# A change to a kernel

A Trainium2 kernel in Tile. Each change is traced through the code before it is run; then its result is given, and at the end why.

## The inputs

From the reference program:

~~~python
kernel_name = 'mk_conv_preact_d4_conv_nchw128_c5f77c'
~~~

The reference program's inputs, by name, type and shape:

~~~text
x: float32 [8, 128, 56, 56]
L0_conv_W_qkv: float32 [128, 384]
L0_conv_b_qkv: float32 [384]
L0_conv_lepe_w: float32 [128, 1, 3, 3]
L0_conv_lepe_b: float32 [128]
L0_conv_W_o: float32 [128, 128]
L0_conv_b_o: float32 [128]
L1_conv_gamma: float32 [128]
L1_conv_beta: float32 [128]
L1_conv_w_in: float32 [256, 128]
L1_conv_b_in: float32 [256]
L1_conv_w_ih: float32 [512, 256]
L1_conv_b_ih: float32 [512]
L1_conv_w_hh: float32 [512, 512]
L1_conv_b_hh: float32 [512]
L1_conv_w_out: float32 [128, 512]
L1_conv_b_out: float32 [128]
L2_conv_w3: float32 [128, 128, 3, 3]
L2_conv_w1: float32 [128, 128]
L2_conv_b: float32 [128, 128]
L3_conv_w1: float32 [128, 128, 3, 3]
L3_conv_w2: float32 [128, 128, 3, 3]
L3_conv_gamma1: float32 [128]
L3_conv_beta1: float32 [128]
L3_conv_mean1: float32 [128]
L3_conv_var1: float32 [128]
L3_conv_gamma2: float32 [128]
L3_conv_beta2: float32 [128]
L3_conv_mean2: float32 [128]
L3_conv_var2: float32 [128]
~~~

## The kernel

This version passes the check below. Parts that the changes do not touch are left out, as marked.

~~~python
import itertools
from contextlib import ExitStack
import ml_dtypes
import numpy as np
import concourse.bass as bass
import concourse.tile as tile
from concourse import mybir
from concourse._compat import with_exitstack
F32 = mybir.dt.float32
I32 = mybir.dt.int32
BF16 = mybir.dt.bfloat16
U32 = mybir.dt.uint32
# ... lines 13 to 15 left out
PSUM = bass.MemoryType.PSUM
P = 128
B = 8
HW = 56
NPX = HW * HW
NW = 7
WS = 8
NWIN = NW * NW
WPX = WS * WS
BLK = NW * WPX
NBLK = NPX // BLK
TOPK = 4
QSCALE = 128.0 ** -0.5
RIN, RH = 256, 512
KI, KH = RIN // P, RH // P
PW = HW + 2
EPS = 1e-5
NCH = 17
TC = 186
LEAD = NCH * TC - NPX
WARM = 56
CL = P // 4
# ... lines 38 to 40 left out
def conv_stack_kernel(ctx: ExitStack, tc: tile.TileContext, a: dict, out: bass.AP):
    nc = tc.nc
    const = ctx.enter_context(tc.tile_pool(name="const", bufs=1))
    xpool = ctx.enter_context(tc.tile_pool(name="x", bufs=1))
    small = ctx.enter_context(tc.tile_pool(name="small", bufs=2))
    dram = ctx.enter_context(tc.tile_pool(name="dram", bufs=1, space=bass.MemoryType.DRAM))
    X = xpool.tile([P, B, NPX], F32, name="X")
    xkeep = dram.tile([B, P, NPX], F32, name="xkeep")
    def load_const(name, shape, pool=None):
        t = (pool or const).tile(shape, F32, name=f"c_{name}", tag=f"c_{name}")
        nc.scalar.dma_start(t, a[name])
        return t
    def load_x(b, lo, hi, engine):
        cols = slice(lo * BLK, hi * BLK)
        engine.dma_start(X[:, b, cols], a["x"][b][:, cols])
    for lo, hi in ((0, 2), (2, 4), (4, 6), (6, 7)):
# ... lines 57 to 63 stand in the diff
    nc.vector.memset(eps, EPS)
    def inv_std(var, n, name):
        sd = small.tile([P, n], F32, name=f"sd_{name}", tag=f"sd{n}")
        nc.scalar.activation(sd, var, AF.Sqrt, bias=eps)
        r = small.tile([P, n], F32, name=f"r_{name}", tag=f"r{n}")
        nc.vector.reciprocal(r, sd)
        return sd, r
    def channel_stats(b, mv, name):
        st = small.tile([P, NBLK, 6], F32, name=f"st_{name}", tag="st")
        for i in range(NBLK):
            nc.vector.bn_stats(st[:, i, :], X[:, b, i * BLK : (i + 1) * BLK])
        nc.vector.bn_aggr(mv, st.rearrange("p i s -> p (i s)"))
    def group_stats(mean, var, n, psum, tag, name):
        pm = psum.tile([P, n], F32, name=f"pm_{name}", tag=tag)
        nc.tensor.matmul(pm, gavg, mean, start=True, stop=True)
        gm = small.tile([P, n], F32, name=f"gm_{name}", tag=f"gm{n}")
        nc.vector.tensor_copy(gm, pm)
        d = small.tile([P, n], F32, name=f"d_{name}", tag=f"d{n}")
        nc.vector.tensor_sub(d, mean, gm)
        e = small.tile([P, n], F32, name=f"e_{name}", tag=f"e{n}")
        nc.vector.tensor_mul(e, d, d)
        nc.vector.tensor_add(e, e, var)
        pv = psum.tile([P, n], F32, name=f"pv_{name}", tag=tag)
        nc.tensor.matmul(pv, gavg, e, start=True, stop=True)
        return gm, d, pv
    def group_norm(b, psum, tag, name, mv=None):
        if mv is None:
            mv = small.tile([P, 2], F32, name=f"mv_{name}", tag="mv")
            channel_stats(b, mv, name)
        gm, _, pv = group_stats(mv[:, 0:1], mv[:, 1:2], 1, psum, tag, name)
        _, r = inv_std(pv, 1, name)
        return gm, r
    keep = ctx.enter_context(tc.tile_pool(name="keep", bufs=1))
    broken = keep.tile([1, 1], I32, name="broken")
    bg = keep.tile([P, KH], F32, name="bg")
    held = keep.tile([P, KH * (NCH - 1) * B // 16], F32, name="held")
    between = ExitStack()
    samp = between.enter_context(tc.tile_pool(name="samp", bufs=2))
    with ExitStack() as l0:
        c0 = l0.enter_context(tc.tile_pool(name="c0", bufs=1))
        strip = l0.enter_context(tc.tile_pool(name="strip", bufs=2))
        win = l0.enter_context(tc.tile_pool(name="win", bufs=2))
        ps_s = l0.enter_context(tc.tile_pool(name="ps_s", bufs=1, space=PSUM))
        ps_t = l0.enter_context(tc.tile_pool(name="ps_t", bufs=1, space=PSUM))
        def load(name, shape, src, engine, dtype=F32):
# ... lines 109 to 115 left out
        for lo, hi in ((0, 4), (4, 7)):
# ... lines 117 to 127 left out
        RING = 6
        ring = c0.tile([P, 4 * RING + 1, P], F32, name="ring", tag="ring")
# ... lines 130 to 145 left out
        qs, ks, selrs, v3s, lepes, os_, st1, norms = {}, {}, {}, {}, {}, {}, {}, {}
# ... lines 147 to 151 left out
        def psum(shape, name, dtype=F32):
            pool, tag = begun[-1] if begun else next(banks)
            return pool.tile(shape, dtype, name=name, tag=tag)
        def store(wait, engine, dst, src):
# ... lines 156 to 159 left out
        def measure(b):
            st = norms[b] = {}
            mv = small.tile([P, 2], F32, name=f"mv0_{b}", tag="mv0", bufs=3)
            stt = small.tile([P, NBLK, 6], F32, name=f"st0_{b}", tag="st0", bufs=3)
            def stats(i):
                nc.vector.bn_stats(stt[:, i, :], X[:, b, i * BLK : (i + 1) * BLK])
                if i == NBLK - 1:
                    nc.vector.bn_aggr(mv, stt.rearrange("p i s -> p (i s)"))
            def mean_mm():
                st["pm"] = psum([P, 1], f"pm0_{b}")
                nc.tensor.matmul(st["pm"], gavg, mv[:, 0:1], start=True, stop=True)
            def mean_end():
                st["gm"] = small.tile([P, 1], F32, name=f"gm0_{b}", tag="gm0", bufs=4)
                nc.vector.tensor_copy(st["gm"], st["pm"])
                d = small.tile([P, 1], F32, name=f"d0_{b}", tag="d0")
                nc.vector.tensor_sub(d, mv[:, 0:1], st["gm"])
                st["e"] = small.tile([P, 1], F32, name=f"e0_{b}", tag="e0")
                nc.vector.tensor_mul(st["e"], d, d)
                nc.vector.tensor_add(st["e"], st["e"], mv[:, 1:2])
            def var_mm():
                st["pv"] = psum([P, 1], f"pv0_{b}")
                nc.tensor.matmul(st["pv"], gavg, st["e"], start=True, stop=True)
            def first_root():
                sd = small.tile([P, 1], F32, name="sd0", tag="sd1")
# ... lines 184 to 191 left out
                nc.vector.tensor_scalar(v, st["pv"], EPS, None, ALU.add)
# ... lines 193 to 201 left out
        def preparation(b):
            st = norms.pop(b)
            xm = samp.tile([P, NWIN], F32, name=f"xm_{b}", tag="xm", bufs=1)
            first = samp.tile([P, NWIN, WPX], F32, name="vp_first", tag="kT") if b == 0 else None
            kT = samp.tile([P, NWIN, WPX], F32, name=f"kT_{b}", tag="kT")
            ks[b] = kT
            def normalise(i, scalar=False):
                dst = xw[:, i * NW : (i + 1) * NW, :].rearrange("p j (u v) -> p j u v", v=WS)
                src = X[:, b, i * BLK : (i + 1) * BLK].rearrange("p (u j v) -> p j u v", u=WS, v=WS)
# ... lines 211 to 213 left out
                    nc.vector.tensor_scalar(dst, src, st["gm"], st["r"], ALU.subtract, ALU.mult)
# ... lines 215 to 217 left out
            def normal(i):
                normalise(i)
                sums(i)
# ... lines 221 to 351 left out
                nc.vector.scalar_tensor_tensor(X[:, b, cols], st["py"], bo, X[:, b, cols], ALU.add, ALU.add)
# ... lines 353 to 361 left out
        ET = mybir.EngineType
        known = {}
        landed = [tc.alloc_semaphore(f"landed{k}") for k in range(RING)]
# ... lines 365 to 395 left out
        def fetch(p, last=None):
            for W, t in itertools.product((2 * p, 2 * p + 1), range(TOPK)):
# ... lines 398 to 408 left out
                dma.then_inc(landed[W % RING], 16)
                tc.no_tile_sem_insts.add(dma.ins.name)
# ... lines 411 to 463 left out
        def values(p):
            s_ = pairs[p]
            flat = ring.rearrange("p s c -> p (s c)")
            for W in (2 * p, 2 * p + 1):
                nc.tensor.wait_ge(landed[W % RING], 16 * (TOPK - W % 2) * (W // RING + 1))
            po = s_["po"] = psum([P, 2, 2, WPX], f"po_{p}")
            for o in range(2):
                for h in range(2):
                    for c in range(2):
                        for g in range(4):
# ... lines 474 to 478 left out
                            tc.declare_no_dep(mm.ins, group=f"rows{2 * p + o}", reason="waits on landed")
# ... lines 480 to 482 left out
            t = s_["turned"] = win.tile([P, 2, 4, CL], F32, name=f"turned_{p}", tag="turned", bufs=1)
# ... lines 484 to 516 left out
        def job(ready, due, get, scalar=False, size=ONE, name=None, behind=()):
# ... lines 518 to 523 left out
        order.enter_context(tc.manual_schedule(engines={ET.PE, ET.Activation, ET.DVE, ET.Pool}))
        def warm(n, cols):
            t = psum([P, cols], "warm")
            zeros = vrow[0].rearrange("p u v -> p (u v)")
            for _ in range(n):
                nc.tensor.matmul(t, zeros[:, :P], zeros[:, :cols], start=True, stop=True)
# ... lines 530 to 532 left out
        stats, mean, var = made[measure, 0] = measure(0)
# ... lines 534 to 540 left out
        _, keys, image, pixels, means, route, normalise, sums = made[preparation, 0] = preparation(0)
# ... lines 542 to 630 left out
        for lo, hi, n, f in sorted(loose, key=lambda t: t[0]):
# ... lines 632 to 652 left out
        at = 2 + KI
# ... lines 654 to 670 left out
        def rest():
# ... lines 672 to 715 left out
    def warm(n, psum, tag):
        t = psum.tile([P, P], F32, name="warm", tag=tag)
        for _ in range(n):
            nc.tensor.matmul(t, gavg, gavg, start=True, stop=True)
    with ExitStack() as l1:
        c1 = l1.enter_context(tc.tile_pool(name="c1", bufs=1))
        pre = ExitStack()
        ps_1 = pre.enter_context(tc.tile_pool(name="ps_1", bufs=1, space=PSUM))
        whh, wih, win_t, wout = weights
        at = np.cumsum([0] + [n for _, n in VECTORS])
        gamma, beta, bin_, bih, bhh, bout = (vecs[:, lo:hi] for lo, hi in zip(at, at[1:]))
        borders = pre.enter_context(ExitStack())
        borders.enter_context(tc.manual_schedule(engines={mybir.EngineType.PE}))
# ... lines 729 to 735 left out
        gm, d, pv = group_stats(mean, var, B, ps_1, "pa", "l1")
        warm(14, ps_1, "pa")
        sd, r = inv_std(pv, B, "l1")
# ... lines 739 to 755 left out
        nc.scalar.activation(root, sdb, AF.Tanh)
        nc.vector.tensor_mul(rb, rb, gamma)
        scl = keep.tile([P, B], F32, name="scl")
        nc.vector.tensor_scalar(scl, r, rb, None, ALU.mult)
        pre.close()
        fast = ExitStack()
        row = fast.enter_context(tc.tile_pool(name="row", bufs=2))
        ps_r = fast.enter_context(tc.tile_pool(name="ps_r", bufs=1, space=PSUM))
        ps_a = fast.enter_context(tc.tile_pool(name="ps_a", bufs=1, space=PSUM))
        NC = NCH * B
        blocks = wih.rearrange("p k (f i c) -> p k i f c", i=2, c=P)
        mixed = c1.tile([P, 4, KH // 2, P], F32, name="mixed")
        nc.gpsimd.tensor_tensor(mixed[:, 0], blocks[:, 0, 1], blocks[:, 1, 1], ALU.add)
        nc.gpsimd.tensor_tensor(mixed[:, 1], mixed[:, 0], blocks[:, 0, 0], ALU.subtract)
        nc.gpsimd.tensor_tensor(mixed[:, 2], blocks[:, 0, 0], blocks[:, 0, 1], ALU.subtract)
        nc.gpsimd.tensor_tensor(mixed[:, 3], blocks[:, 1, 0], mixed[:, 1], ALU.subtract)
        def pieces(t):
            c = 0 if t >= LEAD else 1
            at = c * TC + t - LEAD
# ... lines 775 to 786 stand in the diff
        def known(s):
            return s - TC if s >= TC else None
        seam = row.tile([P, KH, NCH - 1, B], F32, name="seam", bufs=1)
        def centred(s):
            xn = row.tile([P, 2, NCH, B], F32, name=f"xn_{s}", tag="xn")
            for t in range(2):
                c, src = pieces(pixel(s) + t)
                if c:
                    nc.gpsimd.memset(xn[:, t, :c], 0.0)
                nc.gpsimd.tensor_tensor(
                    xn[:, t, c:], src,
                    ctr.rearrange("p (o b) -> p o b", o=1).broadcast_to((P, NCH - c, B)), ALU.subtract,
                )
                nc.gpsimd.tensor_tensor(
                    xn[:, t, c:], xn[:, t, c:],
                    scl.rearrange("p (o b) -> p o b", o=1).broadcast_to((P, NCH - c, B)), ALU.mult,
                )
            return xn
        def shrunk(s, xn):
            inp = row.tile([P, KI, 2, NC], F32, name=f"inp_{s}", tag="inp")
# ... lines 807 to 836 left out
        def gathered(s, f, q, g):
            (p1, p2, p6), (p7, p5, p3), p4 = (q[0][:, k] for k in range(3)), (q[1][:, k] for k in range(3)), q[2][:, 0]
            lo, hi = bg[:, 2 * f : 2 * f + 1], bg[:, 2 * f + 1 : 2 * f + 2]
# ... lines 840 to 848 left out
        def gates(s):
            return [row.tile([P, KH, NC], F32, name=f"g_{s + t}", tag="g", bufs=6) for t in range(2)]
# ... lines 851 to 854 left out
        def step(s, g, prev, hs):
            ps = [ps_r.tile([P, 2, NC], F32, name=f"ps_{s}_{f}", tag=f"ps{f}") for f in range(2)]
            def mm(f, ks):
# ... lines 858 to 865 left out
            def end(f, n):
                v = row.tile([P, 2, NC], F32, name=f"v_{s}_{f}", tag=f"v{f}")
                for i in range(0, 2, n):
                    to = hs[f][:, s % 2, i : i + n].rearrange("p k c b -> p k (c b)")
# ... lines 870 to 873 left out
                    nc.scalar.activation(to, x, AF.Tanh)
            if prev:
                for f in range(2):
                    mm(f, (0, 1))
            for f in range(2):
                if prev:
                    mm(f, (2, 3))
                end(f, 2 if f or known(s) is None else 1)
        def outputs(s, hs):
            po = ps_a.tile([P, 2, NCH, B], F32, name=f"po_{s}", tag="po")
            def part(ks):
                for k in ks:
                    nc.tensor.matmul(po, wout[:, k, :], hs[k // 2][:, :, k % 2], start=(k == 0), stop=(k == KH - 1))
            def end():
                part((2, 3))
                for t in range(2):
                    c, dst = pieces(pixel(s) + t)
                    nc.vector.scalar_tensor_tensor(dst, po[:, t, c:], bout, dst, ALU.add, ALU.add)
            return [lambda: part((0, 1)), end]
        with tc.manual_schedule(engines={ET.PE, ET.Activation, ET.DVE, ET.Pool}):
# ... lines 894 to 900 stand in the diff
            d, g = differences(0, inp), gates(0)
            gathered(0, 0, products(0, 0, inp, d), g)
            for s in range(0, END, 2):
                hs = [row.tile([P, 2, 2, NCH, B], F32, name=f"hs{f}_{s}", tag=f"hs{f}", bufs=3) for f in range(2)]
                more = s + 2 < FRESH
                if s >= FRESH:
                    g = [recall(s), recall(s + 1)]
                if more:
                    ahead = shrunk(s + 2, xn)
                if todo:
                    todo.pop(0)()
# ... lines 912 to 920 left out
                step(s, g[0], prev, hs)
                if todo:
                    todo.pop(0)()
                if more:
                    gathered(s + 2, 0, products(s + 2, 0, inp, d), nxt)
                step(s + 1, g[1], hs, hs)
                if pixel(s) + 2 == LEAD and s >= WARM:
# ... lines 928 to 937 stand in the diff
                if s >= WARM:
                    todo = outputs(s, hs)
                if s + 2 == WARM:
                    first = [row.tile([P, 2, 2, NCH, B], F32, name=f"first{f}", tag=f"hs{f}", bufs=3) for f in range(2)]
                    for f in range(2):
                        nc.vector.tensor_copy(first[f][:, 1, :, 1:, :], hs[f][:, 1, :, : NCH - 1, :])
                        nc.gpsimd.memset(first[f][:, 1, :, 0, :], 0.0)
                        nc.gpsimd.tensor_copy(seam[:, 2 * f : 2 * f + 2], hs[f][:, 1, :, : NCH - 1, :])
# ... lines 946 to 955 stand in the diff
        nc.gpsimd.tensor_mul(seam, seam, seam)
        nc.gpsimd.tensor_scalar(seam, seam, SEAM * SEAM, None, ALU.is_le)
        part = seam.rearrange("p k c b -> p (k c b)")
        while part.shape[1] > held.shape[1]:
            half = part.shape[1] // 2
            out_ = part[:, :half] if half > held.shape[1] else held
            nc.gpsimd.tensor_tensor(out_, part[:, :half], part[:, half:], ALU.mult)
            part = out_
        nc.scalar.activation(root, prev[1][:, 1, 1, 0, 0:1], AF.Sqrt, bias=eps, scale=0.0)
        fast.close()
    between.close()
    def convolutions(held=None):
        with ExitStack() as l2:
            c2 = l2.enter_context(tc.tile_pool(name="c2", bufs=1))
            few = l2.enter_context(tc.tile_pool(name="few", bufs=2))
            ps_g = l2.enter_context(tc.tile_pool(name="ps_g", bufs=2, space=PSUM))
            def padded(pool, name, shape):
                p = pool.tile(shape, F32, name=name, tag=name)
                if len(shape) == 3:
                    nc.gpsimd.memset(p[:, 0:PW:PW - 1, :], 0.0)
                    nc.gpsimd.memset(p[:, :, 0:PW:PW - 1], 0.0)
                else:
                    nc.gpsimd.memset(p[:, :, 0:PW:PW - 1, :], 0.0)
                return p
# ... lines 980 to 994 stand in the diff
            bnv = few.tile([P, 2, 4], F32, name="bnv")
            for k in range(2):
                for v, n in enumerate(("gamma", "beta", "mean", "var")):
                    nc.sync.dma_start(
                        bnv[:, k, v : v + 1], a[f"L3_conv_{n}{k + 1}"].rearrange("(p o) -> p o", o=1)
# ... lines 1000 to 1073 stand in the diff
                nc.vector.scalar_tensor_tensor(
                    X[:, b, cols], pcs.pop(n).rearrange("p u v -> p (u v)"), bsum, X[:, b, cols], ALU.add, ALU.add
                )
            def transformed(name):
                w = pool2.tile([P, 9, P], F32, name=f"t_{name}", tag="t")
                nc.sync.dma_start(w, a[name])
                u = c2.tile([P, 3, 6, P], F32, name=f"u_{name}", tag=f"u_{name}")
# ... lines 1081 to 1083 left out
                def first():
                    dve.tensor_scalar(at[:, 0], g[:, 0], 0.25, None, ALU.mult)
                    dve.tensor_copy(at[:, 5], g[:, 2])
                return u, [
                    first,
# ... lines 1089 to 1091 left out
                    lambda: dve.scalar_tensor_tensor(at[:, 4], g[:, 2], 4.0, g[:, 0], ALU.mult, ALU.add),
                    lambda: dve.scalar_tensor_tensor(at[:, 3], g[:, 1], 2.0, at[:, 4], ALU.mult, ALU.add),
# ... lines 1094 to 1097 left out
            def batch_norms():
                for k, (sc, sh) in enumerate(bn):
                    ga, be, me, va = (bnv[:, k, v : v + 1] for v in range(4))
                    sd = few.tile([P, 1], F32, name=f"sdb{k}", tag="sdb")
# ... lines 1102 to 1117 left out
            mv3 = few.tile([P, B, 2], F32, name="mv3", bufs=1)
            st3 = few.tile([P, NBLK, 6], F32, name="st3", bufs=1)
            def stats3(b, i):
                nc.vector.bn_stats(st3[:, i, :], X[:, b, i * BLK : (i + 1) * BLK])
                if i == NBLK - 1:
                    nc.vector.bn_aggr(mv3[:, b, :], st3.rearrange("p i s -> p (i s)"))
# ... lines 1124 to 1127 left out
            def scales(gm, sd, lo, hi):
                r, off = rs[:, lo:hi], offs[:, lo:hi]
                nc.vector.reciprocal(r, sd)
                nc.vector.tensor_tensor(off, gm, r, ALU.mult)
                nc.vector.tensor_scalar(off, off, -1.0, None, ALU.mult)
                nc.vector.tensor_scalar(shs[:, lo:hi], off, bn[1][1], None, ALU.add)
# ... lines 1134 to 1138 left out
            def six(dst, src, func, bias, scale):
                rows = lambda t: t.rearrange("p k (r t) -> p k r t", t=H4)
                nc.scalar.activation(dst[:, 1:5], src, func, bias=bias, scale=scale)
                to, of = rows(dst), rows(src)
                nc.scalar.activation(to[:, 0, :, 1:], of[:, 3, :, : H4 - 1], func, bias=bias, scale=scale)
                nc.scalar.activation(to[:, 5, :, : H4 - 1], of[:, 0, :, 1:], func, bias=bias, scale=scale)
            def part3(k):
                return parts3[k % 2][:, :, : (CUT[k + 1] - CUT[k]) * H4]
            def normal3(b, k):
                cols = slice((CUT[k] - 1) * HW, (CUT[k + 1] - 1) * HW)
                six(part3(k), X[:, b, cols].rearrange("p (x k) -> p k x", k=4), AF.Identity,
# ... lines 1150 to 1211 stand in the diff
                    if (b, i) == (1, 4):
                        batch_norms()
                    if i == 0 and b in (1, 3):
                        weights.append(transformed(f"w{(b + 1) // 2}c_t"))
                    if 1 <= b <= 4 and i >= 3:
                        for f in weights[-1][1][i - 3 + 4 * ((b - 1) % 2) :][:1]:
                            f()
            (ua, _), (ub, _) = weights
            p2.close()
            c3 = l2.enter_context(tc.tile_pool(name="c3", bufs=1))
            blk = l2.enter_context(tc.tile_pool(name="blk", bufs=2))
            ps_w = l2.enter_context(tc.tile_pool(name="ps_w", bufs=6, space=PSUM))
            va = padded(c3, "va", [P, 6, PW, H4])
            vb = padded(c3, "vb", [P, 6, PW, H4])
# ... lines 1226 to 1252 left out
            def products(u, v, i, name):
                pc = []
                for pair in ((1, 3), (2, 4), (0, 5)):
                    bank = ps_w.tile([P, 2, 256], F32, name=f"{name}_{pair[0]}", tag="pw")[:, :, : RB * H4]
# ... lines 1257 to 1282 left out
            class Rest:
                def mean_mm(self):
                    self.pm = ps_g.tile([P, B - 1], F32, name="pm_rest", tag="pg")
                    nc.tensor.matmul(self.pm, gavg, mv3[:, 1:, 0], start=True, stop=True)
                def mean_end(self):
                    self.gm, self.e = (few.tile([P, B - 1], F32, name=f"{k}_rest", bufs=1) for k in "ge")
                    nc.vector.tensor_copy(self.gm, self.pm)
                    nc.vector.tensor_sub(self.e, mv3[:, 1:, 0], self.gm)
                    nc.vector.tensor_mul(self.e, self.e, self.e)
                    nc.vector.tensor_add(self.e, self.e, mv3[:, 1:, 1])
                def var_mm(self):
                    self.pv = ps_g.tile([P, B - 1], F32, name="pv_rest", tag="pg")
                    nc.tensor.matmul(self.pv, gavg, self.e, start=True, stop=True)
                def root(self):
                    sd = few.tile([P, B - 1], F32, name="sd_rest", bufs=1)
                    nc.scalar.activation(sd, self.pv, AF.Sqrt, bias=eps)
                    scales(self.gm, sd, 1, B)
# ... lines 1300 to 1306 left out
            def block(u, v, i, name, small=lambda: None, first=None):
# ... lines 1308 to 1311 left out
                if first:
                    settle(middle)
                    settle(waiting)
                    first()
# ... lines 1316 to 1318 left out
            def layer3(b, begin):
                more, rest = b + 1 < B, Rest()
                for i in range(NB):
                    name = f"pc3a_{b}_{i}"
                    small = {2: rest.mean_mm, 3: rest.var_mm}.get(i) if b == 0 else None
                    y = block(ua, va, i, name, small or (lambda: None), begin.get(i))
                    def relu(i=i, y=y, name=name):
                        mid = edges[i % 2]
                        six(mid, y, AF.Relu, bn[0][1], bn[0][0])
                        outer, inner, ends = column_sums(vb, 1 + i * RB, mid, name)
                        outer()
                        middle.append(inner)
# ... lines 1331 to 1337 stand in the diff
                        if i == 3:
                            behind.append(rest.root)
                for i in range(NB):
                    name = f"pc3b_{b}_{i}"
                    y = block(ub, vb, i, name)
                    def affine(i=i, y=y, name=name):
                        u = blk.tile([P, RB * H4, 4], F32, name=f"u_{name}", tag="u")
                        flat, cols = u.rearrange("p x k -> p (x k)"), slice(i * RB * HW, (i + 1) * RB * HW)
                        n = 1 if more or i + 1 < NB else 2
                        def part(h):
                            x = slice(h * (RB * H4 // n), (h + 1) * (RB * H4 // n))
                            nc.scalar.activation(
                                u[:, x], y[:, :, x].rearrange("p k x -> p x k"), AF.Identity,
                                bias=shs[:, b : b + 1], scale=bn[1][0],
                            )
                        def residual(h):
                            w = flat.shape[1] // n
                            f, x = flat[:, h * w : (h + 1) * w], X[:, b, cols][:, h * w : (h + 1) * w]
                            nc.vector.scalar_tensor_tensor(f, x, rs[:, b : b + 1], f, ALU.mult, ALU.add)
                            nc.vector.scalar_tensor_tensor(f, f, 0.0, x, ALU.max, ALU.add)
                            (nc.sync, nc.scalar)[h].dma_start(out[b][:, cols][:, h * w : (h + 1) * w], f)
                        for h in range(n):
                            part(h)
                            waiting.append(lambda h=h: residual(h))
                        if more:
# ... lines 1363 to 1365 left out
                            waiting.extend((inner, ends))
                    behind.append(affine)
            with ExitStack() as order:
                if held is not None:
                    order.enter_context(tc.manual_schedule(engines={ET.PE, ET.Activation, ET.DVE, ET.Pool}))
                for k in range(2):
                    outer, inner, ends = into_va("begin", k, nc.vector, True)
# ... lines 1373 to 1379 stand in the diff
                for fs in (behind, middle, waiting):
                    settle(fs)
    convolutions(held)
    flag = nc.values_load(broken[0:1, 0:1], min_val=0, max_val=1,
                          skip_runtime_bounds_check_because="the result of a comparison")
    with tc.If(flag > 0):
        for b in range(B):
            nc.sync.dma_start(X[:, b, :], xkeep[b])
        with ExitStack() as l1:
            c1 = l1.enter_context(tc.tile_pool(name="c1b", bufs=1))
            sequential_rnn(tc, a, X, c1, *rnn_weights(nc, c1, a), bine, bg, bout, ctr, scl)
# ... lines 1391 to 1401 left out
def sequential_rnn(tc, a, X, c1, win_t, wih, whh, wout, bine, bg, bout, ctr, scl):
    nc = tc.nc
    with ExitStack() as st:
        seq = st.enter_context(tc.tile_pool(name="seq", bufs=1))
        row = st.enter_context(tc.tile_pool(name="seqrow", bufs=2))
# ... lines 1407 to 1410 left out
def _sequential_rnn(tc, a, X, c1, row, ps_r, ps_h, ps_a, win_t, wih, whh, wout, bine, bg, bout, ctr, scl):
# ... lines 1412 to 1421 left out
    RB = HW * B
# ... lines 1423 to 1459 left out
    def outputs(off, h):
        u = next(uid)
        state = {}
        def mm(k):
# ... lines 1464 to 1472 left out
    def recur(i, between):
# ... lines 1474 to 1476 left out
        for t in range(HW):
            src, at = (hs[i], t - 1) if t else (hs[1 - i], HW - 1)
# ... lines 1479 to 1485 left out
            for f in range(2):
                part = row.tile([P, RH // 2], F32, name=f"part_{u}_{t}_{f}", tag=f"part{f}")
# ... lines 1488 to 1494 left out
            while todo and (len(between) - len(todo)) * every <= t:
                todo.pop(0)()
        for step in todo:
            step()
    def row_pair(off, last):
        recur(0, gate_inputs(off + HW, xg[1]))
        recur(1, outputs(off, hs[0]) + ([] if last else gate_inputs(off + 2 * HW, xg[0])))
        for step in outputs(off + HW, hs[1]):
# ... lines 1503 to 1505 left out
    npair = HW // 2
    with tc.For_i(0, npair - 1, 1) as i:
        row_pair(i * (2 * HW), False)
    row_pair((npair - 1) * 2 * HW, True)
ORDER = np.arange(P).reshape(CL, 4).T.reshape(P)
def _layouts(inputs):
    g = {k: np.asarray(v) for k, v in inputs.items()}
    ch = np.arange(P)
# ... lines 1514 to 1519 stand in the diff
        g["L0_conv_lepe_w"].reshape(4, CL, 3, 3).transpose(1, 3, 2, 0)
    )
    a = {
        "x": g["x"][:, ORDER].reshape(B, P, NPX),
        "lepe_d": lepe.reshape(3 * CL, 3, 4, CL),
        "w_in_t": g["L1_conv_w_in"].T[ORDER],
# ... lines 1526 to 1532 stand in the diff
        "ident": np.eye(P, dtype=ml_dtypes.bfloat16),
        "gavg": (ORDER[:, None] // 4 == ORDER[None, :] // 4).astype(one) / one(4),
        "hmask": (ch[:, None] // 16 % 2 == np.arange(2)[None, :]).astype(one),
        "hsum": (ch[:, None] % 32 == np.arange(B)[None, :]).astype(one),
        "m1": (~same).astype(one),
    }
    for name in ("b_qkv", "lepe_b"):
# ... lines 1540 to 1566 left out
~~~

## The check

Each version is built for the chip and then run in the instruction-level simulator with its race detector on. The run must end, and the outputs must be finite and agree with the reference within bounds. A version can fail by a data race, a semaphore race, a deadlock, NaN or inf, wrong values, a read of memory that it has not written, or a refusal by the build. The simulator fills memory that was never written with NaN and refuses most reads of bytes that still belong to an earlier tile. Tile gives a tile its slot at its first write; tiles of one tag take their slots in the order in which the code first writes them, while other ready work may be reordered; a deadlock over slots is found when the kernel is built.

## Change 1, to the kernel above

~~~diff
--- before.py
+++ after.py
@@ -57,7 +57,7 @@
         load_x(0, lo, hi, nc.sync)
     gavg = load_const("gavg", [P, P])
     mv1 = const.tile([P, B, 2], F32, name="mv1")
-    st2 = const.tile([P, 8, 6], F32, name="st2")
+    st2 = const.tile([P, B, 8, 6], F32, name="st2")
     root = const.tile([P, 1], F32, name="root")
     vecs = const.tile([P, 14], F32, name="vecs")
     eps = const.tile([P, 1], F32, name="eps")
@@ -775,12 +775,15 @@
             return c, X[:, :, at : at + (NCH - 1 - c) * TC + 1 : TC].rearrange("p b c -> p c b")
         CHUNK = 32
         cuts = list(range(0, TC, CHUNK)) + [TC]
-        own_, rest = X[:, 0, : TC - LEAD], X[:, 0, TC - LEAD :].rearrange("p (c t) -> p c t", t=TC)
-        tiles = [rest[:, :, lo:hi] for lo, hi in zip(cuts, cuts[1:])]
-        tiles.insert(-1, own_[:, : cuts[-2] - LEAD])
-        tiles.append(own_[:, cuts[-2] - LEAD :])
-        def stats(j):
-            nc.vector.bn_stats(st2[:, j, :], tiles[j])
+        SPANS = len(cuts) + 1
+        def stats(b, j):
+            own_, rest = X[:, b, : TC - LEAD], X[:, b, TC - LEAD :].rearrange("p (c t) -> p c t", t=TC)
+            if j in (SPANS - 3, SPANS - 1):
+                part = own_[:, : cuts[-2] - LEAD] if j == SPANS - 3 else own_[:, cuts[-2] - LEAD :]
+            else:
+                k = j - (j == SPANS - 2)
+                part = rest[:, :, cuts[k] : cuts[k + 1]]
+            nc.vector.bn_stats(st2[:, b, j, :], part)
         kept = dram.tile([WARM, P, KH, NCH, B], F32, name="kept")
         def pixel(s):
             return TC - WARM + s if s < WARM else s - WARM
@@ -894,7 +897,7 @@
             END = WARM + TC
             FRESH = TC
             prev, todo = None, []
-            done = cuts[1:-1]
+            done, known_ = cuts[1:-1], []
             xn = centred(0)
             inp = shrunk(0, xn)
             xn = centred(2)
@@ -928,10 +931,12 @@
                     for f in range(2):
                         nc.gpsimd.memset(hs[f][:, 1, :, 0, :], 0.0)
                 if done and s >= WARM and pixel(s) > done[0] + 1:
-                    stats(len(cuts) - 2 - len(done))
-                    if len(done) == 1:
-                        stats(len(cuts) - 2)
+                    spans = [len(cuts) - 2 - len(done)] + [SPANS - 3] * (len(done) == 1)
+                    known_.extend((b, j) for b in range(B) for j in spans)
                     done.pop(0)
+                for b, j in known_[: 1 if len(done) else 2]:
+                    stats(b, j)
+                del known_[: 1 if len(done) else 2]
                 prev = hs
                 if more:
                     g = nxt
@@ -946,10 +951,9 @@
                     prev = first
             for part in todo:
                 part()
-            assert not done and len(tiles) <= 8
-            for j in range(len(tiles) - 2, len(tiles)):
-                stats(j)
-        known = st2[:, : len(tiles), :]
+            assert not done and not known_ and SPANS == 8
+            for j in range(SPANS - 2, SPANS):
+                stats(0, j)
         for f in range(2):
             part = seam[:, 2 * f : 2 * f + 2]
             nc.gpsimd.tensor_sub(part, prev[f][:, 1, :, : NCH - 1, :], part)
@@ -980,15 +984,14 @@
             pad3 = padded(c2, "pad3", [P, PW, PW])
             p2 = ExitStack()
             pool2 = p2.enter_context(tc.tile_pool(name="pool2", bufs=1))
-            ps_c = p2.enter_context(tc.tile_pool(name="ps_c", bufs=4, space=PSUM))
+            ps_c = p2.enter_context(tc.tile_pool(name="ps_c", bufs=6, space=PSUM))
+            turned = [padded(pool2, f"turned{j}", [P, PW, PW]) for j in range(3)]
             pads = [pad3, padded(pool2, "pad2", [P, PW, PW])]
-            g3 = pool2.tile([3 * CL, 4, PW * PW], F32, name="g3")
-            w3 = pool2.tile([3 * CL, 3, 4, CL], F32, name="w3")
+            w1, m1, wm = (pool2.tile([P, P], F32, name=n) for n in ("w1", "m1", "wm"))
+            for t, n in ((w1, "w1_t"), (m1, "m1"), (wm, "w3_m")):
+                nc.sync.dma_start(t, a[n])
+            w3 = pool2.tile([P, 2, 4, CL], F32, name="w3")
             nc.sync.dma_start(w3, a["w3_c"])
-            w1 = pool2.tile([P, P], F32, name="w1")
-            nc.sync.dma_start(w1, a["w1_t"])
-            m1 = pool2.tile([P, P], F32, name="m1")
-            nc.sync.dma_start(m1, a["m1"])
             bmat = pool2.tile([P, P], F32, name="bmat")
             nc.sync.dma_start(bmat, a["L2_conv_b"])
             bsum = few.tile([P, 1], F32, name="bsum")
@@ -1000,74 +1003,113 @@
                     )
             bns = few.tile([P, 2, 2], F32, name="bns")
             bn = [(bns[:, k, 0:1], bns[:, k, 1:2]) for k in range(2)]
-            rows3 = g3.rearrange("p r (u v) -> p r u v", v=PW)
-            CH = (0, 10, 18, 34, 50, PW)
-            class Norm:
-                def __init__(self, b, name, st=None):
-                    self.b, self.name = b, name
-                    self.mv = few.tile([P, 2], F32, name=f"mv_{name}", tag="mv2", bufs=3)
-                    self.st = few.tile([P, NBLK, 6], F32, name=f"st_{name}", tag="st2") if st is None else st
-                    self.known = st is not None
-                def stats(self, i):
-                    if not self.known:
-                        nc.vector.bn_stats(self.st[:, i, :], X[:, self.b, i * BLK : (i + 1) * BLK])
-                    if i == NBLK - 1:
-                        nc.vector.bn_aggr(self.mv, self.st.rearrange("p i s -> p (i s)"))
+            gm2, rs2, of2 = (few.tile([P, B], F32, name=n, bufs=1) for n in ("gm2", "rs2", "of2"))
+            class Groups:
+                def __init__(self, mv, gm, name):
+                    self.mv, self.gm, self.name, self.n = mv, gm, name, mv.shape[1]
+                def small(self, kind):
+                    return few.tile([P, self.n], F32, name=f"{kind}_{self.name}", tag=f"{kind}_{self.name}", bufs=1)
                 def mean_mm(self):
-                    self.pm = ps_g.tile([P, 1], F32, name=f"pm_{self.name}", tag="pg")
-                    nc.tensor.matmul(self.pm, gavg, self.mv[:, 0:1], start=True, stop=True)
+                    self.pm = ps_g.tile([P, self.n], F32, name=f"pm_{self.name}", tag="pg")
+                    nc.tensor.matmul(self.pm, gavg, self.mv[:, :, 0], start=True, stop=True)
                 def mean_end(self):
-                    self.gm = few.tile([P, 1], F32, name=f"gm_{self.name}", tag="gm2")
                     nc.vector.tensor_copy(self.gm, self.pm)
-                    self.e = few.tile([P, 1], F32, name=f"e_{self.name}", tag="e2")
-                    nc.vector.tensor_sub(self.e, self.mv[:, 0:1], self.gm)
+                    self.e = self.small("e")
+                    nc.vector.tensor_sub(self.e, self.mv[:, :, 0], self.gm)
                     nc.vector.tensor_mul(self.e, self.e, self.e)
-                    nc.vector.tensor_add(self.e, self.e, self.mv[:, 1:2])
+                    nc.vector.tensor_add(self.e, self.e, self.mv[:, :, 1])
                 def var_mm(self):
-                    self.pv = ps_g.tile([P, 1], F32, name=f"pv_{self.name}", tag="pg")
+                    self.pv = ps_g.tile([P, self.n], F32, name=f"pv_{self.name}", tag="pg")
                     nc.tensor.matmul(self.pv, gavg, self.e, start=True, stop=True)
                 def root(self):
-                    self.sd = few.tile([P, 1], F32, name=f"sd_{self.name}", tag="sd2")
+                    self.sd = self.small("sd")
                     nc.scalar.activation(self.sd, self.pv, AF.Sqrt, bias=eps)
+            class Norms(Groups):
+                def __init__(self, lo, hi):
+                    self.lo, self.hi = lo, hi
+                    mv = few.tile([P, hi - lo, 2], F32, name=f"mv_l2_{lo}", tag=f"mv_l2_{lo}", bufs=1)
+                    super().__init__(mv, gm2[:, lo:hi], f"l2_{lo}")
+                def stats(self, b):
+                    if held is None:
+                        st = few.tile([P, NBLK, 6], F32, name=f"st_l2_{b}", tag="st2")
+                        for i in range(NBLK):
+                            nc.vector.bn_stats(st[:, i, :], X[:, b, i * BLK : (i + 1) * BLK])
+                    else:
+                        st = st2[:, b]
+                        for j in range(SPANS - 2, SPANS) if b else ():
+                            stats(b, j)
+                    nc.vector.bn_aggr(self.mv[:, b - self.lo], st.rearrange("p i s -> p (i s)"))
                 def invert(self):
-                    self.r = few.tile([P, 1], F32, name=f"r_{self.name}", tag="r2")
-                    nc.vector.reciprocal(self.r, self.sd)
-                def normal(self, cs):
-                    if cs[0] == 0:
-                        self.invert()
-                    lo, hi = max(CH[cs[0]], 1), min(CH[cs[-1] + 1], PW - 1)
-                    nc.vector.tensor_scalar(
-                        pads[self.b % 2][:, lo:hi, 1 : 1 + HW],
-                        X[:, self.b, (lo - 1) * HW : (hi - 1) * HW].rearrange("p (u v) -> p u v", v=HW),
-                        self.gm, self.r, ALU.subtract, ALU.mult,
-                    )
-            def spread(b, c):
-                flat = pads[b % 2].rearrange("p u v -> p (u v)")
-                lo, hi = CH[c] * PW, CH[c + 1] * PW
-                for r in range(4):
-                    for k in range(3):
-                        n = hi - lo - k
-                        dst = g3[k * CL : (k + 1) * CL, r, lo : lo + n]
-                        src = flat[r * CL : (r + 1) * CL, lo + k : lo + k + n]
-                        if r == k:
-                            nc.scalar.copy(dst, src)
-                        else:
-                            (nc.sync, nc.gpsimd)[(r + k) % 2].dma_start(dst, src)
+                    at = slice(self.lo, self.hi)
+                    nc.vector.reciprocal(rs2[:, at], self.sd)
+                    nc.vector.scalar_tensor_tensor(of2[:, at], self.gm, -1.0, rs2[:, at], ALU.mult, ALU.mult)
+            CHUNKS = ((0, 18), (18, 34), (34, 50), (50, PW))
+            BEGIN = ((0, 10), (10, 18), *CHUNKS[1:])
+            def inside(b, rows):
+                lo, hi = max(rows[0], 1), min(rows[1], PW - 1)
+                return lo, hi, X[:, b, (lo - 1) * HW : (hi - 1) * HW].rearrange("p (u v) -> p u v", v=HW)
+            def plain(b, rows, scalar=True):
+                lo, hi, x = inside(b, rows)
+                dst = pads[b % 2][:, lo:hi, 1 : 1 + HW]
+                if scalar:
+                    nc.scalar.activation(dst, x, AF.Identity, bias=of2[:, b : b + 1], scale=rs2[:, b : b + 1])
+                else:
+                    nc.vector.tensor_scalar(dst, x, gm2[:, b : b + 1], rs2[:, b : b + 1], ALU.subtract, ALU.mult)
+            def swapped(b, rows, h):
+                lo, hi, x = inside(b, rows)
+                to, of = slice(64 * h, 64 * h + 64), slice(64 - 64 * h, 128 - 64 * h)
+                nc.scalar.activation(
+                    turned[1][to, lo:hi, 1 : 1 + HW], x[of], AF.Identity,
+                    bias=of2[of, b : b + 1], scale=rs2[of, b : b + 1],
+                )
+            def shifted2(b, rows, k, direct=False):
+                lo, hi, x = inside(b, rows)
+                for j in (0, 2):
+                    c = (k + 1 + j) % 4
+                    to, of = slice(k * CL, (k + 1) * CL), slice(c * CL, (c + 1) * CL)
+                    if direct:
+                        nc.vector.tensor_scalar(
+                            turned[j][to, lo:hi, 1 : 1 + HW], x[of],
+                            gm2[of, b : b + 1], rs2[of, b : b + 1], ALU.subtract, ALU.mult,
+                        )
+                    else:
+                        (nc.sync, nc.gpsimd)[j // 2].dma_start(
+                            turned[j][to, rows[0] : rows[1], :], pads[b % 2][of, rows[0] : rows[1], :]
+                        )
             pcs = {}
-            def within(n):
-                i = n % NBLK
-                pcs[n] = ps_c.tile([P, WS, HW], F32, name=f"pc2_{n}", tag="pc")
-                for dy in range(3):
-                    for r in range(4):
-                        nc.tensor.matmul(
-                            pcs[n][r * CL : (r + 1) * CL], w3[:, dy, r, :],
-                            rows3[:, r, i * WS + dy : i * WS + dy + WS, :HW], start=(dy == 0), stop=False,
-                        )
-            def between(n):
-                b, i = divmod(n, NBLK)
-                nc.tensor.matmul(
-                    pcs[n], w1, pads[b % 2][:, 1 + i * WS : 1 + (i + 1) * WS, 1 : 1 + HW], start=False, stop=True
-                )
+            RING = [(y, x) for y in range(3) for x in range(3) if (y, x) != (1, 1)]
+            ROWS, left = 4, {}
+            DONE = [(4 * k + 2) // 3 for k in range(ROWS)]
+            def taps(t):
+                for s in range(3 * t, 3 * t + 3):
+                    for k in range(ROWS):
+                        n, part = divmod(s - 4 * k, 3)
+                        if not 0 <= n < B * NBLK:
+                            continue
+                        b, i = divmod(n, NBLK)
+                        if part == k == 0:
+                            pcs[n] = ps_c.tile([P, WS, HW], F32, name=f"pc2_{n}", tag="pc")
+                        own = slice(k * CL, (k + 1) * CL)
+                        for c in range(4):
+                            if part == 0:
+                                w, src, y, x = w1[own, c * CL : (c + 1) * CL], pads[b % 2], 1, 1
+                            else:
+                                w, (y, x) = w3[own, part - 1, c, :], RING[2 * k + part - 1]
+                                src = pads[b % 2] if c == k else turned[(c - k - 1) % 4]
+                            mm = nc.tensor.matmul(
+                                pcs[n][c * CL : (c + 1) * CL], w,
+                                src[own, i * WS + y : (i + 1) * WS + y, x : x + HW],
+                                start=(k == 0 and part == 0), stop=(k == ROWS - 1 and part == 2),
+                                skip_group_check=True,
+                            )
+                            if k and part == c == 0:
+                                tc.add_manual_dep(
+                                    mm.ins, left.pop((k - 1, n)).name,
+                                    mybir.DependencyInfo(mybir.DependencyClass.Sync, mybir.DependencyReason.DATA),
+                                    reason="another row tile adds to the bank",
+                                )
+                        if part == 2 and k < ROWS - 1:
+                            left[k, n] = mm.ins
             def add(n):
                 b, i = divmod(n, NBLK)
                 cols = slice(i * BLK, (i + 1) * BLK)
@@ -1150,62 +1192,85 @@
                     offs[:, b : b + 1], rs[:, b : b + 1])
             ET = mybir.EngineType
             weights, verdict = [], None
-            norms = [Norm(0, "l2_0", known if held is not None else None), Norm(1, "l2_1")]
+            first, second, others = Norms(0, 1), Norms(1, 2), Norms(2, B)
+            few3 = Groups(mv3[:, 0:1, :], few.tile([P, 1], F32, name="gm3", bufs=1), "l3_0")
+            LAST = B * NBLK - 4
             with ExitStack() as order:
                 if held is not None:
                     order.enter_context(tc.manual_schedule(engines={ET.PE, ET.Activation, ET.DVE, ET.Pool}))
-                for i in range(NBLK):
-                    norms[0].stats(i)
+                first.stats(0)
                 warm(8, ps_g, "pg")
-                norms[0].mean_mm()
-                norms[0].mean_end()
-                norms[0].var_mm()
+                first.mean_mm()
+                first.mean_end()
+                first.var_mm()
                 warm(26, ps_g, "pg")
-                norms[1].stats(0)
-                norms[0].root()
-                for c in range(5):
-                    norms[0].normal([c])
-                    spread(0, c)
                 nc.vector.tensor_mul(w1, w1, m1)
+                nc.vector.tensor_mul(m1, wm, m1)
+                nc.vector.tensor_sub(wm, wm, m1)
+                nc.vector.tensor_add(w1, w1, wm)
+                first.root()
+                first.invert()
+                for n, rows in enumerate(BEGIN):
+                    plain(0, rows, False)
+                    swapped(0, rows, 0)
+                    if n < 2:
+                        shifted2(0, rows, 0, True)
+                    swapped(0, rows, 1)
                 nc.vector.tensor_reduce(bsum, bmat, AX.X, ALU.add)
-                for i in range(1, NBLK):
-                    norms[1].stats(i)
-                for n in range(B * NBLK):
-                    b, i = divmod(n, NBLK)
-                    if i == 0 and b + 2 <= B:
-                        norms.append(Norm((b + 2) % B, f"l2_{b + 2}"))
-                    then = norms[b + 1]
-                    within(n)
-                    if i == 1:
-                        then.mean_mm()
-                        then.mean_end()
-                    if i == 2:
-                        then.var_mm()
-                        then.root()
-                    if n % 2:
-                        between(n - 1)
-                        between(n)
-                        add(n - 1)
+                starts = (0, 1, 2, 4, 6)
+                for _, n, k in sorted((starts[n] + k, n, k) for n in range(5) for k in range(4)):
+                    if n > 1 or k:
+                        shifted2(0, BEGIN[n], k)
+                second.stats(1)
+                for t in range(B * NBLK + ROWS):
+                    b, i = divmod(t, NBLK)
+                    taps(t)
+                    if t == 0:
+                        second.mean_mm()
+                        second.mean_end()
+                    if t == 1:
+                        second.var_mm()
+                        second.root()
+                        second.invert()
+                    if t < 6:
+                        others.stats(2 + t)
+                    if t == 6:
+                        others.mean_mm()
+                        others.mean_end()
+                    if t == 7:
+                        others.var_mm()
+                        others.root()
+                        others.invert()
+                    n = t - ROWS
+                    if n >= 0:
                         add(n)
-                    if i == 3 and b + 1 < B:
-                        then.normal([0, 1])
-                        then.normal([2])
-                        then.normal([3, 4])
-                    if b + 1 == B and i == 2:
+                    if 0 < n <= LAST:
+                        stats3(*divmod(n - 1, NBLK))
+                    for to in (b, b + 1):
+                        if not 1 <= to < B:
+                            continue
+                        at = t - NBLK * (to - 1)
+                        if 2 <= at <= 5:
+                            plain(to, CHUNKS[at - 2])
+                        for rows, i0, free in zip(CHUNKS, (0, 2, 4, 6), (2, 4, 6, 6)):
+                            for h in range(2):
+                                if at == free + DONE[2 * h + 1]:
+                                    swapped(to, rows, h)
+                            if at - free in DONE:
+                                shifted2(to, rows, DONE.index(at - free))
+                    if (b, i) == (B - 2, 3):
+                        few3.mean_mm()
+                        few3.mean_end()
+                    if (b, i) == (B - 2, 4):
+                        few3.var_mm()
+                        few3.root()
+                        scales(few3.gm, few3.sd, 0, 1)
+                    if (b, i) == (B - 1, 3):
                         for part in parts3:
                             nc.gpsimd.memset(part[:, 0, 0 :: H4], 0.0)
                             nc.gpsimd.memset(part[:, 5, H4 - 1 :: H4], 0.0)
-                    if b + 1 == B and i == 3:
-                        scales(then.gm, then.sd, 0, 1)
-                    if b + 1 == B and i in (4, 5):
+                    if b == B - 1 and i in (4, 5):
                         normal3(0, i - 4)
-                    if b + 1 < B:
-                        for c in {3: (0, 1), 4: (2,), 6: (3, 4)}.get(i, ()):
-                            spread(b + 1, c)
-                    if b + 2 <= B:
-                        norms[b + 2].stats(i)
-                    if b >= 2 and n + 1 < B * NBLK:
-                        stats3(b - 1, i)
                     if held is not None and b == 1 and i in (3, 5):
                         verdict = verdict or judge()
                         verdict[i == 5]()
@@ -1331,7 +1396,7 @@
                         waiting.append(ends)
                     behind.append(relu)
                     if b == 0:
-                        for k in {0: range(4), 1: range(4, NBLK)}.get(i, ()):
+                        for k in {0: range(LAST % NBLK, NBLK)}.get(i, ()):
                             stats3(B - 1, k)
                         if i == 2:
                             rest.mean_end()
@@ -1373,7 +1438,6 @@
                     for f in (inner, outer, ends):
                         f()
                     normal3(0, k + 2)
-                stats3(B - 2, NBLK - 1)
                 begin = {k - 2: lambda k=k: [f() for f in into_va("begin", k)] for k in (2, 3)}
                 for b in range(B):
                     layer3(b, {} if b else begin)
@@ -1514,6 +1578,7 @@
     one = np.float32
     same = ORDER[:, None] % 4 == ORDER[None, :] % 4
     conv = lambda w: w[ORDER][:, ORDER].transpose(1, 2, 3, 0).reshape(P, 9, P)
+    ring = [n for n in range(9) if n != 4]
     w3 = conv(g["L2_conv_w3"]).reshape(4, CL, 3, 3, 4, CL)
     lepe = np.zeros((3, CL, 3, 4, CL), one)
     lepe[:, np.arange(CL), :, :, np.arange(CL)] = (
@@ -1526,7 +1591,9 @@
         "w_ih_t": g["L1_conv_w_ih"].T,
         "w_hh_t": g["L1_conv_w_hh"].T,
         "w_out_t": g["L1_conv_w_out"].T[:, ORDER],
-        "w3_c": np.stack([w3[r, :, :, :, r, :] for r in range(4)]).transpose(3, 1, 2, 0, 4).reshape(3 * CL, 3, 4, CL),
+        "w3_c": np.stack([w3[r, :, :, :, r, :] for r in range(4)]).reshape(4, CL, 9, CL)[:, :, ring]
+        .reshape(4, CL, 4, 2, CL).transpose(2, 1, 3, 0, 4).reshape(P, 2, 4, CL),
+        "w3_m": conv(g["L2_conv_w3"])[:, 4],
         "w1_t": g["L2_conv_w1"].T[ORDER][:, ORDER],
         "w1c_t": conv(g["L3_conv_w1"]),
         "w2c_t": conv(g["L3_conv_w2"]),
~~~

### Trace

1. Hunks in order.
   - `st2` grows to [P, 8, 8, 6].
   - `stats(b, j)` replaces `tiles`.
   - A queue `known_` spreads all eight images' bn_stats over the recurrence.
   - The tail calls only `stats(0, j)`.
   - In `convolutions`, `ps_c` goes from 4 to 6 banks. `g3` is replaced by three `turned` images, `w3` is repacked, and `wm` is new.
   - `Norm` is replaced by `Groups`/`Norms` with `gm2`, `rs2`, `of2`.
   - `spread`, `within` and `between` are replaced by `plain`, `swapped`, `shifted2` and `taps`, with a manual dependency.
   - The main loop is rewritten for 60 trips, and the `stats3` bookkeeping moves.
   - Host layouts add `ring` and `w3_m`.

2. Spans. LEAD = 17*186-3136 = 26, so `own_` has 160 columns and `rest` is 16*186 = 2976. `cuts` is 0,32,...,160,186 (7 entries), so SPANS = 8. j 0..4 take rest spans 0..4, j=5 takes own[:134], j=6 gives k=5 (160..186), and j=7 takes own[134:]. This is the old order, and the counts sum to 3136.

3. Does `known_` drain, and only after the outputs are final? A span joins at pixel(s) = cut+2. The outputs of s-2 were popped from `todo` earlier in the same trip, so pixels up to cut+1 are written. Eight entries drain one per trip over 16 trips. The last trigger is pixel 162, s=218: 16 entries at two per trip need 8 trips, and s=218..240 gives 12. `assert not done and not known_ and SPANS == 8` holds.

4. Who writes `st2[:, b, 6:8]` for b>0? `for j in range(SPANS - 2, SPANS) if b else ():` parses as a conditional iterable, so `Norms.stats` writes them just before `bn_aggr`. The bare `stats` inside the method skips class scope and reaches the enclosing function's last definition, `def stats(b, j)`. Images 1..7 have unmodified X then: `add` starts at t=4 on image 0 and reaches image 1 at t=11, while `others.stats` ends at t=5.

5. Weights. ORDER[p] = 4*(p%32)+p//32, so `same` means the same 32-partition block. `w1` becomes w1*m1 + (wm - wm*m1), which is the cross-block 1x1 plus the in-block centre tap. `w3_c` lands as (k, in, 2, group, out) with taps ring[2k], ring[2k+1], matching `RING[2 * k + part - 1]`. For c != k, `turned[(c-k-1)%4]` at row block k must hold group c. `shifted2` puts c=(k+1+j)%4 there for j=0,2, and `swapped` puts group k+2 for j=1. All eight off-centre taps and the centre are covered once.

6. Banks: 6 of `ps_c` plus 2 of `ps_g` fill 8. Window n opens at s=3n; row 3 ends at s=3n+14, that is trip n+4, where `add(n)` follows. The slot of n is reused by n+6, two trips after that add. The last value, 3*55+14 = 179, is the last s of 60 trips.

7. Do two row tiles write one bank together? The Trainium skill's PSUM page says different row tiles may not write the same bank at the same time and that software must order them. Row k begins n at 3n+4k; row k-1 ended at 3n+4k-2. The first matmul of row k takes `left.pop((k - 1, n))`, the last matmul of the previous row, with class Sync. Per the skill, matmuls start and complete in program order, so holding c=0 holds the later ones and the named matmul covers its predecessors. The edge runs from the later instruction to the earlier name, the same direction as `issue_after`'s edges. At one s the rows touch different n: s=12 gives 4,2,1,0. The bank is protected.

8. Flags: `start` is set only for k=0, part 0, once per c. Each clears its own 32-partition quadrant, so later rows accumulate. Operands sit at 32k, outputs at 32c, and N=448 fits a bank.

9. Are `turned` rows overwritten too soon or filled too late? Row k finishes window i at offset i+DONE[k], DONE=(0,2,3,4). Windows read rows 8i..8i+9, so chunks (0,18),(18,34),(34,50),(50,58) are last read by windows 2,4,6,6, which equals `free`. Writes come after `taps(t)` at free+DONE[k]. `swapped` waits for DONE[1]=2 for rows 0,1 and DONE[3]=4 for rows 2,3. The latest write is offset 10; the next image's first reads of chunks 2 and 3 are at 11 and 13, and of chunk 0 at 7 against writes from 2 to 6. Chunk 1 is written at 4..8, and window 2 reads it from 9. `swapped` reads X of `to` by offset 10, while `add` changes that image from 11. The order is right.

10. `pads[to % 2]` belonged to image to-2. Row 3 reads its chunks 0..3 last at offsets -1,1,3,3 relative to 7(to-1); `plain` writes at 2,3,4,5. `shifted2` of chunk 0 at offset 2 follows `plain` in the same trip; the others come later. For image 0, BEGIN covers rows 0..57. k=0 of its first two pieces is direct, and the sorted loop issues the rest before `taps(0)`.

11. First reads of scales: `second.invert` at t=1 precedes `plain(1)` at t=2. `others.invert` at t=7 precedes `plain(2)` at t=9. `of2` = -gm*r feeds Identity correctly. In the direct form, x and its scalars share one start quadrant, so VectorE sees no mixed input quadrants.

12. Layer 3 statistics: trips give indices 0..51 (n<=52), and `range(LAST % NBLK, NBLK)` = 3..6 of image 7 gives 52..55. The removed `stats3(B-2, 6)`, index 48, now falls at n=49. `few3` reads `mv3[:,0]` at t=45, aggregated at t=11. The definition of `parts3` is left out; if it shares `pad3`, image 6's last read is t=52 = (7,3), and the memsets follow `taps` in that trip.

13. Space: `g3` (53824 B) leaves and three `turned` (40368 B) arrive, so this phase shrinks. `st2` adds 1344 B throughout; the total cannot be formed. All borders of `turned` are cleared by `padded`, so no tap reads unwritten bytes.

14. No fault follows from the printed lines. The riskiest new access is four row tiles adding into one bank; the `tc.add_manual_dep(` with class Sync closes it. The remaining doubt is unseen space totals and the builder's treatment of that edge. The forecast is that the version should pass.

Verdict before the run: it passes the check (chance of passing: 77 in 100).

### Result

The version failed with a data race.

~~~text
PsumBankConflict: PSUM bank conflict (core 0): PE WRITE(pc2_0_47104) and the earlier PE WRITE(pc2_0_47104) both use PSUM bank 2, partitions 0-31, and nothing orders them: the earlier instruction is PE instruction #20264 and engine PE is only synchronized with PE instructions through #20229. PSUM collision: two Tensor Engine matmuls from different row tiles (stationary operands at SBUF partitions 0 and 32, tiling mode 32x32) write the same PSUM bank quadrant (partitions 0-31 and 0-31) without ordering. The PE array runs different row tiles of one tiling mode concurrently; on trn2 this is NRT error 1004 (PSUM_COLLISION) at 4 or more fp32 columns per matmul and silently wrong sums at 1-2 columns.
Prior Instruction I-47113 :  PE Matmult out=[dt.float32@pc2_0_47104_set:[[448, 32], [1, 448]]] in=[dt.float32@pad3_46935_set+1:[[3364, 32], [58, 8], [1, 56]], dt.float32@w3_46962_set+128:[[256, 32], [1, 32]]] start_tensor_calc=False stop_tensor_calc=False tile_size=(32, 32) tile_position=(0, 0) 
Current Instruction I-47136 :  PE Matmult out=[dt.float32@pc2_0_47104_set:[[448, 32], [1, 448]]] in=[dt.float32@pad3_46935_set+107707:[[3364, 32], [58, 8], [1, 56]], dt.float32@w1_46956_set+4096:[[128, 32], [1, 32]]] start_tensor_calc=False stop_tensor_calc=False tile_size=(32, 32) tile_position=(32, 0) 
~~~

## Why change 1 failed

Another version passed the same check. Against the failing version (the hunks that bear on the fault; 5 others are left out):

~~~diff
--- before.py
+++ after.py
@@ -1078,12 +1078,20 @@
                         )
             pcs = {}
             RING = [(y, x) for y in range(3) for x in range(3) if (y, x) != (1, 1)]
-            ROWS, left = 4, {}
-            DONE = [(4 * k + 2) // 3 for k in range(ROWS)]
+            ROWS, LAG, passed = 4, 5, {}
+            mark = few.tile([1, 1], F32, name="mark", bufs=1)
+            DONE = [(LAG * k + 2) // 3 for k in range(ROWS)]
+            def after(late, early):
+                tc.add_manual_dep(
+                    late, early.name,
+                    mybir.DependencyInfo(mybir.DependencyClass.Sync, mybir.DependencyReason.DATA),
+                    reason="row tiles share a bank",
+                )
             def taps(t):
                 for s in range(3 * t, 3 * t + 3):
+                    left = False
                     for k in range(ROWS):
-                        n, part = divmod(s - 4 * k, 3)
+                        n, part = divmod(s - LAG * k, 3)
                         if not 0 <= n < B * NBLK:
                             continue
                         b, i = divmod(n, NBLK)
@@ -1103,13 +1111,12 @@
                                 skip_group_check=True,
                             )
                             if k and part == c == 0:
-                                tc.add_manual_dep(
-                                    mm.ins, left.pop((k - 1, n)).name,
-                                    mybir.DependencyInfo(mybir.DependencyClass.Sync, mybir.DependencyReason.DATA),
-                                    reason="another row tile adds to the bank",
-                                )
-                        if part == 2 and k < ROWS - 1:
-                            left[k, n] = mm.ins
+                                after(mm.ins, passed[s - (LAG - 2)])
+                        left = left or (part == 2 and k < ROWS - 1)
+                    if left:
+                        token = nc.gpsimd.memset(mark, 0.0)
+                        after(token.ins, mm.ins)
+                        passed[s] = token.ins
             def add(n):
                 b, i = divmod(n, NBLK)
                 cols = slice(i * BLK, (i + 1) * BLK)
~~~

The message names two matmuls on `pc2_0`. I-47113 is row tile 0's last tap of window 0 at `c` = 0, s = 2: `w3` +128 is the second of its two taps. I-47136 is row tile 1's first matmul at s = 4: `w1` +4096 is partition 32. Both write bank 2, partitions 0-31.

The code meant `tc.add_manual_dep(` from the second to `left.pop((k - 1, n))` to order them. That edge names the `c` = 3 matmul issued after #20264. Had it become a wait, PE would be synchronized past #20264; the message says only through #20229. So the edge produced no wait. Tile gives two TensorE instructions queue order only, which does not suffice across row tiles.

The repair sends the order through another engine: `after(token.ins, mm.ins)` makes a Pool memset wait for PE, and `after(mm.ins, passed[s - (LAG - 2)])` makes PE wait for Pool. With `LAG` = 5, row k starts at 3n+5k and row k-1 ended three steps earlier, so the index is right. This supplies a real wait, so it cures the fault.

The Trainium skill's PSUM page makes the hazard real on trn2. Twelve matmuls stand between the named pair (three of window 0, the one of `second.mean_mm()`, eight of window 1), so whether they would overlap on a chip is unclear (not run).

The trace in hindsight. Step 7 went wrong. It found the right bank, row tiles and rule, then closed the question with "The bank is protected." It assumed that `mybir.DependencyClass.Sync` between two PE instructions yields a semaphore wait, and checked only the edge's direction and its target.

Both ends of the edge are `nc.tensor.matmul`. Tile emits a wait only where the needed tick is ahead of what the engine has observed, and leaves two TensorE instructions to queue order, with row tiles as the stated exception. Those facts, set beside the printed call, made it doubtful before the run that the edge would add a wait; that it added none is known from the message. Program order of starts and completions, which the step also cited, does not stop different row tiles from running together; the Trainium skill's TensorE page shows such matmuls starting about 4 ns apart.

Step 14 repeats the error by naming that call as the closing line. The other counts hold on recounting: spans, drain trips, `DONE` = (0, 2, 3, 4) and the statistics indices.

To carry over. When a change lets several row tiles of one tiling mode accumulate into one PSUM bank quadrant under Tile, check that each hand-over has a wait that really reaches PE or an explicit drain; a manual Sync edge from PE to PE gave no wait here, while a round trip through another engine did.
